# A change to a kernel

A Trainium2 kernel in raw Bass. Each change is traced through the code before it is run; then its result is given, and at the end why.

## The inputs

From the reference program:

~~~python
kernel_name = 'mk_xattn_ffn_d2_seqx_r8_c143a3'
~~~

The reference program's inputs, by name, type and shape:

~~~text
x: float32 [2, 256, 128]
ctx_1024: float32 [2, 512, 128]
mask_BxS2_bf1: bool [2, 512]
L0_xattn_Wq: float32 [128, 128]
L0_xattn_Wk: float32 [128, 128]
L0_xattn_Wv: float32 [128, 128]
L0_xattn_Wo: float32 [128, 128]
L0_xattn_bo: float32 [128]
L0_ffn_W_router: float32 [128, 8]
L0_ffn_b_router: float32 [8]
L0_ffn_W1: float32 [8, 128, 512]
L0_ffn_b1: float32 [8, 512]
L0_ffn_W2: float32 [8, 512, 128]
L0_ffn_b2: float32 [8, 128]
L1_xattn_cos: float32 [512, 32]
L1_xattn_sin: float32 [512, 32]
L1_xattn_ln_lat_g: float32 [128]
L1_xattn_ln_lat_b: float32 [128]
L1_xattn_ln_ctx_g: float32 [128]
L1_xattn_ln_ctx_b: float32 [128]
L1_xattn_Wq: float32 [128, 1024]
L1_xattn_Wkv: float32 [128, 2048]
L1_xattn_Wo: float32 [1024, 128]
L1_xattn_bo: float32 [128]
L1_ffn_weight: float32 [128, 128]
L1_ffn_bias: float32 [128]
~~~

## The kernel

This version passes the check below. Parts that the changes do not touch are left out, as marked.

~~~python
import math
from contextlib import ExitStack
import numpy as np
import concourse.bass as bass
from concourse import mybir
P = 128
B, S, S2, D = 2, 256, 512, 128
T, C = B * S, B * S2
TT, CT = T // P, C // P
QT, KT = S // P, S2 // P
H = 16
DK0 = D // H
DK1 = 64
PAIRS = H // 2
G = H // 4
E, FF, FT = 8, 4 * D, 4
NPART = 3
ROWS = NPART * NPART * DK0
MASK_ROW = ROWS
MAX_ROW = 96
NEG = 1.0e10
EPS = 1e-5
CLIP = 11.0
RING = 8
UNITS = B * H
ONE_ONE = float(np.uint32(0x3F803F80).view(np.float32))
MAGIC = 1.5 * 2.0 ** 23
def build(nc, a, out):
    f32, bf16, u8 = mybir.dt.float32, mybir.dt.bfloat16, mybir.dt.uint8
    ALU, ACT, AX = mybir.AluOpType, mybir.ActivationFunctionType, mybir.AxisListType
    ctx = ExitStack()
    with ctx:
        def sb(name, shape, dt=f32):
            return ctx.enter_context(nc.sbuf_tensor(name, shape, dt))
        def sem(name):
            return ctx.enter_context(nc.semaphore(name))
        k_scr = nc.dram_tensor("k_scr", (B, NPART, P, S2), bf16, kind="Internal").ap()
        q_scr = nc.dram_tensor("q_scr", (B, NPART, P, S), bf16, kind="Internal").ap()
        m_scr = nc.dram_tensor("m_scr", (NPART, C), bf16, kind="Internal").ap()
        reg_k = sb("reg_k", [P, 8192])
        Ks = reg_k[:, :].bitcast(bf16).rearrange("p (b h t) -> p b h t", b=B, h=H)
# ... lines 42 to 46 left out
        prob = reg_p[:, :].rearrange("p (r n) -> p r n", r=RING)
# ... lines 48 to 53 left out
        kf = reg_z[:, 0:1024]
        qf = reg_z[:, 1024:1536]
        res = reg_z[:, 1536:2048]
# ... lines 57 to 65 left out
        w1 = sb("w1", [P, E, FF])
        w2 = sb("w2", [P, E, FT, D])
        wv1 = reg_p[:, 7168:8192]
        wo1 = w1[:, 0:2, :].rearrange("p e (a d) -> p (e a) d", a=PAIRS // 2)
        v1 = sb("v1", [P, CT, H * DK1])
        v0 = sb("v0", [P, CT, H, DK0 + 1])
        ctx_tok = sb("ctx_tok", [P, CT, D])
# ... lines 73 to 77 left out
        yT = sb("yT", [P, T])
        l0w = sb("l0w", [P, 4, D])
        wk1 = sb("wk1", [P, 2 * G, P])
        sums = ctxT[:, :].rearrange("p (r q) -> p r q", r=4)
        cosT = sb("cosT", [P, S2])
        half_sums = cosT[:, :].rearrange("p (k q) -> p k q", k=2)
        sinT = sb("sinT", [P, S2])
        maskb = sb("maskb", [P, C], u8)
        mask16 = sb("mask16", [16, C // 16], u8)
        mval = sb("mval", [16, 2, C // 16])
        mpart = sb("mpart", [16, NPART, C // 16], bf16)
# ... lines 89 to 100 left out
        onesb = sb("onesb", [NPART, P], bf16)
        scr1 = sb("scr1", [P, 1])
        st = sb("st", [P, CT, 6])
# ... lines 104 to 123 left out
        st2 = [ctx.enter_context(nc.psum_tensor(f"st{i}", [P, 1024], f32)) for i in range(2)]
        b4, b5, b6, b7 = (ctx.enter_context(nc.psum_tensor(f"b{i}", [P, 512], f32)) for i in (4, 5, 6, 7))
        bank = [st2[0][:, 0:512], st2[0][:, 512:1024], st2[1][:, 0:512], st2[1][:, 512:1024],
                b4[:, :], b5[:, :], b6[:, :], b7[:, :]]
# ... lines 128 to 130 left out
        consts = sem("consts")
        pool_step = sem("pool_step")
        stats = sem("stats")
        pow_done = sem("pow_done")
        dve_step = sem("dve_step")
        normed = sem("normed")
        tr = sem("tr")
        k0_ps, q0_ps, v0_ps = sem("k0_ps"), sem("q0_ps"), sem("v0_ps")
        q0_f, v0_sb = sem("q0_f"), sem("v0_sb")
        parts = sem("parts")
        mparts = sem("mparts")
        scr = [sem(f"scr{b}") for b in range(B)]
        scr_m = sem("scr_m")
        stack = [sem(f"stack{b}") for b in range(B)]
        stack_m = sem("stack_m")
        ctxn = sem("ctxn")
        v1_ps, v1_sb = sem("v1_ps"), sem("v1_sb")
# ... lines 148 to 150 left out
        max_rows = [sem(f"max_rows{q}") for q in range(2 * B)]
        st_ps, st_exp = sem("st_ps"), sem("st_exp")
        clipped, summed = sem("clipped"), sem("summed")
        pv0, o0_sb = sem("pv0"), sem("o0_sb")
        yT_sb = sem("yT_sb")
        rt_lg, rt_ex, rt_w, x_b2 = sem("rt_lg"), sem("rt_ex"), sem("rt_w"), sem("x_b2")
        h_ps, h_sb, y_ps, y_acc = sem("h_ps"), sem("h_sb"), sem("y_ps"), sem("y_acc")
        kp_ps, rot_m, rkey_sb = sem("kp_ps"), sem("rot_m"), sem("rkey_sb")
        rkey_out = [sem(f"rkey_out{i}") for i in range(2)]
        xbias, x_new = sem("xbias"), sem("x_new")
        q1_sb, latT_sb = sem("q1_sb"), sem("latT_sb")
        pv1, o1_sb = sem("pv1"), sem("o1_sb")
        sc_ps, sc_sb = sem("sc_ps"), sem("sc_sb")
        qz_sb, qz_ps, qzT_sb, f_ps, fin = (sem(n) for n in ("qz_sb", "qz_ps", "qzT_sb", "f_ps", "fin"))
        stored = sem("stored")
        block = ctx.enter_context(nc.Block())
        order = []
        maxima = [("mx", q, i) for q in range(2 * B) for i in range(H)]
        def next_maxima(n):
            for _ in range(min(n, len(maxima))):
                order.append(maxima.pop(0))
                if order[-1][2] == H - 1:
                    order.append(("mt", order[-1][1]))
        for i in range(CT):
            next_maxima(2)
            order.append(("v1", CT + i))
        next_maxima(8)
        tail = [[("t1", b * QT), ("t1", b * QT + 1), ("t2", b), ("wo", b), ("yt", b), ("rt", b), ("wt", b), ("b2", b)]
                for b in range(B)]
        left = list(tail[0])
        for u in range(UNITS):
            order.append(("st", u))
            next_maxima(2)
            if u % 4 == 1 and u > 4:
                order.append(("pv", u // 4 - 1))
            if u >= H + 3 and left:
                order.append(left.pop(0))
        order.append(("pv", 2 * G - 1))
        order += left
        order.append(("hid", 0))
        left = list(tail[1])
        for n in range(B * E):
            if n + 1 < B * E:
                order.append(("hid", n + 1))
            if n % 2 == 1:
                order.append(("kp", n // 2))
            order.append(("yy", n))
            if n == E - 1:
                order.append(("ln1", 0))
            if n < E:
                order.append(left.pop(0))
            if n == E + 1:
                order.append(("l1t", 0))
            if E + 2 <= n < E + 6:
                order.append(("q1", 0, n - E - 2))
        for u in range(UNITS):
            order.append(("s1", u))
            if u % 2 == 1 and u >= 3:
                order.append(("o1", u // 2 - 1))
            if u == 0:
                order.append(("ln1", 1))
            if u == 4:
                order.append(("l1t", 1))
            if 6 <= u < 10:
                order.append(("q1", 1, u - 6))
            if u == H + 4:
                order.append(("w1o", 0))
        order += [("o1", UNITS // 2 - 1), ("w1o", 1)]
        misc = {}
        norm = {}
        for item in order:
            if item[0] in ("mt", "t1", "t2", "wo", "yt", "rt", "wt", "b2", "kp", "l1t", "q1", "w1o"):
                misc[item] = len(misc) + 1
            if item[0] in ("wo", "ln1", "w1o"):
                norm[item] = 3 + sum(2 if k[0] == "ln1" else 1 for k in norm)
        @block.sync
        def _(sp):
            def load(dst, src, s):
                sp.dma_start(dst, src).then_inc(s, 16)
            load(x[:, :, :], a["x"].rearrange("t p d -> p t d"), in_x)
            load(ctxT[:, :], a["ctxT"], in_ctxT)
            load(l0w[:, :, :], a["l0w"].rearrange("n p d -> p n d"), in_w0)
            load(maskb[:, :], a["mask"].broadcast_to([P, C]), in_mask)
            load(mask16[:, :], a["mask"].rearrange("a (p n) -> (a p) n", p=16), in_mask)
            load(ctx_tok[:, :, :], a["ctx"].rearrange("t p d -> p t d"), in_ctx)
            load(wv1, a["wv1"], in_wv)
            sp.wait_ge(mparts, 1)
            sp.dma_start(m_scr.rearrange("j (p n) -> p j n", p=16), mpart[:, :, :]).then_inc(scr_m, 16)
            for b in range(B):
                kp = kparts if b == 0 else kparts1
                qp = qparts if b == 0 else qparts1
                sp.wait_ge(parts, b + 1)
                sp.dma_start(k_scr[b].rearrange("j p t -> p j t"), kp).then_inc(scr[b], 16)
                sp.dma_start(q_scr[b].rearrange("j p t -> p j t"), qp).then_inc(scr[b], 16)
                if b == 0:
                    sp.wait_ge(consts, 2)
                    for c in range(B):
                        sp.dma_start(Ks[MAX_ROW:MAX_ROW + NPART, c, :, :].rearrange("j h (k n) -> j (h k) n", n=P),
                                     onesb[:, None, :].broadcast_to([NPART, H * KT, P])).then_inc(stack_m, 16)
                sp.wait_ge(scr[b], 32)
                for i in range(NPART):
                    r = i * NPART * DK0
                    sp.dma_start(Ks[r:r + NPART * DK0, b, :, :],
                                 k_scr[b].rearrange("j (d h) t -> (j d) h t", h=H)).then_inc(stack[b], 16)
                    for j in range(NPART):
                        sp.dma_start(Qs[r + j * DK0:r + (j + 1) * DK0, b, :, :],
                                     q_scr[b, i].rearrange("(d h) t -> d h t", h=H)).then_inc(stack[b], 16)
                if b == 0:
                    sp.wait_ge(scr_m, 16)
                    for c in range(B):
                        for j in range(NPART):
                            sp.dma_start(Ks[MASK_ROW + j:MASK_ROW + j + 1, c, :, :],
                                         m_scr[j:j + 1, c * S2:(c + 1) * S2].rearrange("j (o t) -> j o t", o=1)
                                         .broadcast_to([1, H, S2])).then_inc(stack_m, 16)
            for q in range(2 * B):
                b, h0 = q // 2, 8 * (q % 2)
                sp.wait_ge(mt_parts, q + 1)
                for t in range(QT):
                    for j in range(NPART):
                        sp.dma_start(Qs[MAX_ROW + j:MAX_ROW + j + 1, b, h0:h0 + 8, t * P:(t + 1) * P],
                                     maxpart[t * 8:(t + 1) * 8, q, j, :]).then_inc(max_rows[q], 16)
            sp.wait_ge(tr, 3)
            sp.dma_start(wq1, a["wq1"]).then_inc(in_wq, 16)
            sp.wait_ge(st_ps, UNITS)
            for n in range(B * G):
                b, g = n // G, n % G
                sp.wait_ge(rkey_sb, 2 * (n + 1))
                for part in range(2):
                    for j in range(4):
                        head = 4 * g + j
                        r = 64 * (head % 2) + 32 * part
                        sp.dma_start(kT1[r:r + 32, b, head // 2, :],
                                     rkey[32 * j:32 * j + 32, 2 * (n % 2) + part, :]).then_inc(rkey_out[n % 2], 16)
            sp.wait_ge(h_ps, B * E * FT)
            sp.dma_start(wo1, a["wo1"].rearrange("(a p) d -> p a d", p=P)).then_inc(in_wo, 16)
            sp.wait_ge(fin, 1)
            sp.dma_start(out.rearrange("t p d -> p t d"), qz[:, :, :]).then_inc(stored, 16)
            sp.wait_ge(stored, 16)
        @block.gpsimd
        def _(pool):
            steps = [0]
            def link(ins):
                steps[0] += 1
                ins.then_inc(pool_step, 1)
                pool.wait_ge(pool_step, steps[0])
            nc.gpsimd.memset(mhalf[:, :], -0.5)
            nc.gpsimd.memset(ones[:, :], 1.0)
            nc.gpsimd.memset(onesb[:, :], 1.0)
            nc.gpsimd.memset(tri[:, :, :], 1.0)
            link(nc.gpsimd.memset(ident[:, :], 0.0))
            link(nc.gpsimd.affine_select(out=ident[:, :], in_=ident[:, :], compare_op=ALU.not_equal, fill=1.0,
                                         base=0, pattern=[[-1, P]], channel_multiplier=1))
            link(nc.gpsimd.tensor_copy(identb[:, :], ident[:, :]))
            nc.gpsimd.affine_select(out=tri[:, :, :], in_=tri[:, :, :], compare_op=ALU.is_ge, fill=0.0,
                                    base=-1, pattern=[[1, E], [-1, E]], channel_multiplier=0).then_inc(consts, 1)
            powers = [0]
            def power(tiles):
                powers[0] += 1
                pool.wait_ge(stats, powers[0])
                nc.gpsimd.tensor_tensor(rstd[:, 0:tiles], ve[:, 0:tiles], mhalf[:, :].broadcast_to([P, tiles]),
                                        ALU.pow).then_inc(pow_done, 1)
            power(TT)
            pool.wait_ge(pow_done, 1)
            link(nc.gpsimd.memset(reg_q[64:128, :], ONE_ONE))
            link(nc.gpsimd.memset(v0[:, :, :, DK0:DK0 + 1], 1.0))
            nc.gpsimd.memset(reg_k[64:128, :], 0.0).then_inc(consts, 1)
            pool.wait_ge(consts, 2)
            power(CT)
            pool.wait_ge(in_small, 16 * 8)
            nc.gpsimd.tensor_tensor(xb[:, :, :], x[:, :, :], bias0[:, None, :].broadcast_to([P, TT, D]),
                                    ALU.add).then_inc(xbias, 1)
            for item in order:
                kind = item[0]
                if kind == "wo":
                    power(QT)
                elif kind == "ln1":
                    b = item[1]
                    power(QT)
                    power(QT)
                    pool.wait_ge(x_new, B + b + 1)
                    nc.gpsimd.tensor_tensor(xb[:, b * QT:(b + 1) * QT, :], x[:, b * QT:(b + 1) * QT, :],
                                            bias1[:, None, :].broadcast_to([P, QT, D]), ALU.add).then_inc(xbias, 1)
                elif kind == "kp":
                    n = item[1]
                    pool.wait_ge(rot_m, n + 1)
                    if n >= 2:
                        pool.wait_ge(rkey_out[n % 2], 16 * 8 * (n // 2))
                    q4 = 4 * (n % 2)
                    nc.gpsimd.tensor_tensor(rkey[:, 2 * (n % 2), :], rot[:, q4, :], rot[:, q4 + 1, :],
                                            ALU.subtract).then_inc(rkey_sb, 1)
                    nc.gpsimd.tensor_tensor(rkey[:, 2 * (n % 2) + 1, :], rot[:, q4 + 2, :], rot[:, q4 + 3, :],
                                            ALU.add).then_inc(rkey_sb, 1)
                elif kind == "s1":
                    u = item[1]
                    pool.wait_ge(clipped, u + 1)
                    if u:
                        pool.wait_ge(summed, u)
                    p4 = prob[:, u % RING, :].rearrange("p (k q) -> p k q", k=KT)
                    link(nc.gpsimd.tensor_tensor(half_sums, p4[:, 0:2, :], p4[:, 2:4, :], ALU.add))
                    if u >= 4:
                        pool.wait_ge(pv1, (u - 4) // 2 + 1)
                    nc.gpsimd.tensor_tensor(sums[:, u % 4, :], half_sums[:, 0, :], half_sums[:, 1, :],
                                            ALU.add).then_inc(summed, 1)
                elif kind == "w1o":
                    b = item[1]
                    power(QT)
                    pool.wait_ge(x_new, 2 * B + b + 1)
                    nc.gpsimd.tensor_tensor(xb[:, b * QT:(b + 1) * QT, :], x[:, b * QT:(b + 1) * QT, :],
                                            bias2[:, None, :].broadcast_to([P, QT, D]), ALU.add).then_inc(xbias, 1)
        @block.scalar
        def _(act):
            def load(dst, src, s):
                act.dma_start(dst, src).then_inc(s, 16)
            load(lncol[:, :], a["lncol"], in_cols)
            for dst, name in ((bias0, "bias0"), (bias1, "bias1"), (bias2, "bias2"), (brow, "brow")):
                load(dst[:, :], a[name].broadcast_to([P, dst.shape[1]]), in_small)
            load(wr[:, :], a["wr"], in_small)
            load(b1[:, :, :], a["b1"], in_small)
            load(b2[:, :], a["b2"], in_small)
            load(wf[:, :], a["wf"], in_small)
            for q in range(4):
                load(cosT[32 * q:32 * q + 32, :], a["cosT"], in_rope)
                load(sinT[32 * q:32 * q + 32, :], a["sinT"], in_rope)
            load(wk1[:, :, :], a["wk1"].rearrange("p (n c) -> p n c", n=2 * G), in_wk)
            load(w1[:, :, :], a["w1"].rearrange("e p f -> p e f"), in_w1)
            load(w2[:, :, :, :], a["w2"].rearrange("e (f p) d -> p e f d", p=P), in_w2)
            def values(n):
                act.wait_ge(v1_ps, n + 1)
                nc.scalar.activation(v1[:, n // 2, 512 * (n % 2):512 * (n % 2) + 512], bank[n % 4],
                                     ACT.Copy).then_inc(v1_sb, 1)
            act.wait_ge(q0_ps, 1)
            nc.scalar.activation(qf, bank[6], ACT.Copy, scale=1.0 / math.sqrt(DK0)).then_inc(q0_f, 1)
            for i in range(2):
                act.wait_ge(v0_ps, i + 1)
                nc.scalar.activation(v0[:, 4 * i:4 * i + 4, :, 0:DK0],
                                     bank[2 + i].rearrange("p (c h d) -> p c h d", c=4, h=H),
                                     ACT.Copy).then_inc(v0_sb, 1)
            act.wait_ge(in_cols, 16)
            for i in range(2):
                act.wait_ge(tr, 2 + i)
                nc.scalar.activation(ctxT[:, 512 * i:512 * i + 512], bank[i], ACT.Identity,
                                     scale=lncol[:, 2:3], bias=lncol[:, 3:4]).then_inc(ctxn, 1)
            for n in range(CT):
                values(n)
            for item in order:
                kind = item[0]
                if kind == "v1":
                    values(item[1])
                elif kind == "st":
                    u = item[1]
                    act.wait_ge(st_ps, u + 1)
                    if u >= RING:
                        act.wait_ge(pv0, u // 4 - 1)
                    nc.scalar.activation(prob[:, u % RING, :], st2[u % 2][:, :], ACT.Exp).then_inc(st_exp, 1)
                elif kind == "rt":
                    b = item[1]
# ... lines 407 to 429 left out
                elif kind == "s1":
                    u = item[1]
                    act.wait_ge(st_ps, UNITS + u + 1)
                    if u >= RING:
                        act.wait_ge(pv1, u // 2 - 3)
                        act.wait_ge(summed, u - RING + 1)
                    elif u == 0:
                        act.wait_ge(rkey_sb, 2 * B * G)
# ... lines 438 to 440 left out
                    nc.scalar.activation(prob[:, u % RING, :], st2[u % 2][:, :], ACT.Exp,
                                         scale=DK1 ** -0.5).then_inc(st_exp, 1)
        @block.vector
        def _(dve):
            steps = [0]
            def link(ins):
                steps[0] += 1
                ins.then_inc(dve_step, 1)
                dve.wait_ge(dve_step, steps[0])
            norms = [0]
            def layer_norm(dst, src, first, tiles):
                norms[0] += 1
                for t in range(tiles):
                    last = nc.vector.bn_stats(st[:, t, :], src[:, first + t, :])
                link(last)
                for t in range(tiles):
                    last = nc.vector.bn_aggr(mv[:, t, :], st[:, t, :])
                link(last)
                nc.vector.tensor_scalar_add(ve[:, 0:tiles], mv[:, 0:tiles, 1], EPS).then_inc(stats, 1)
                dve.wait_ge(pow_done, norms[0])
                for t in range(tiles):
                    last = nc.vector.tensor_scalar(dst[:, first + t, :], src[:, first + t, :], mv[:, t, 0:1],
                                                   rstd[:, t:t + 1], ALU.subtract, ALU.mult)
                last.then_inc(normed, 1)
            def split(dst, src, tmp):
                link(nc.vector.tensor_copy(dst[0], src))
                link(nc.vector.tensor_tensor(tmp, src, dst[0], ALU.subtract))
                link(nc.vector.tensor_copy(dst[1], tmp))
                return nc.vector.tensor_tensor(dst[2], tmp, dst[1], ALU.subtract)
            def take(item):
                dve.wait_ge(misc_ps, misc[item])
            dve.wait_ge(in_x, 16)
            layer_norm(y, x, 0, TT)
            dve.wait_ge(in_mask, 32)
            link(nc.vector.tensor_scalar(mval[:, 0, :], mask16[:, :], NEG, NEG, ALU.mult, ALU.subtract))
            split([mpart[:, j, :] for j in range(NPART)], mval[:, 0, :], mval[:, 1, :]).then_inc(mparts, 1)
            for b in range(B):
                dve.wait_ge(k0_ps, b + 1)
                last = nc.vector.tensor_tensor(kf[:, b * S2:(b + 1) * S2], bank[4 + b],
                                               maskb[:, b * S2:(b + 1) * S2], ALU.mult)
            link(last)
            dve.wait_ge(tr, 1)
            nc.vector.tensor_copy(yT[:, :], bank[7]).then_inc(yT_sb, 1)
            for b in range(B):
                kp = kparts if b == 0 else kparts1
                qp = qparts if b == 0 else qparts1
                split([kp[:, j, :] for j in range(NPART)], kf[:, b * S2:(b + 1) * S2], res)
                if b == 0:
                    dve.wait_ge(q0_f, 1)
                split([qp[:, j, :] for j in range(NPART)], qf[:, b * S:(b + 1) * S], res2).then_inc(parts, 1)
                if b == 0:
                    dve.wait_ge(in_ctx, 16)
                    layer_norm(ctx_tok, ctx_tok, 0, CT)
            nc.vector.memset(bank[6], 0.0).then_inc(o0_sb, 1)
            mx = 0
            for item in order:
                kind = item[0]
                if kind == "mx":
                    _, q, i = item
                    mx += 1
                    dve.wait_ge(mx_ps, mx)
                    nc.vector.tensor_reduce(nmax[:, q, i % 2, i // 2:i // 2 + 1], bank[4 + mx % 2], AX.X, ALU.max,
                                            negate=True).then_inc(mx_done, 1)
                elif kind == "mt":
                    q = item[1]
                    take(item)
                    src = bank[7][0:H, 0:P]
                    dst = maxpart[:, q, :, :]
                    link(nc.vector.tensor_copy(dst[:, 0, :], src))
                    nc.vector.tensor_tensor(maxres[:, :], src, dst[:, 0, :], ALU.subtract).then_inc(misc_done, 1)
                    dve.wait_ge(misc_done, misc[item])
                    link(nc.vector.tensor_copy(dst[:, 1, :], maxres[:, :]))
                    nc.vector.tensor_tensor(dst[:, 2, :], maxres[:, :], dst[:, 1, :], ALU.subtract).then_inc(mt_parts, 1)
                elif kind == "pv":
                    g = item[1]
                    dve.wait_ge(pv0, g + 1)
                    if g == 0:
                        dve.wait_ge(stack[1], 16 * 12)
                    nc.vector.tensor_copy(o0[:, g, :], bank[6][:, 0:S]).then_inc(o0_sb, 1)
                elif kind == "t1":
                    t = item[1]
                    take(item)
                    o = bank[7].rearrange("p (h c) -> p h c", h=H)
                    link(nc.vector.reciprocal(rs0[:, t, :], o[:, :, DK0]))
                    nc.vector.tensor_tensor(on0[:, t, :, :], o[:, :, 0:DK0],
                                            rs0[:, t, :, None].broadcast_to([P, H, DK0]), ALU.mult).then_inc(misc_done, 1)
                elif kind == "t2":
                    b = item[1]
                    take(item)
                    nc.vector.tensor_copy(oT0[:, b * S:(b + 1) * S], bank[7][:, 0:S]).then_inc(misc_done, 1)
                elif kind in ("wo", "w1o"):
# ... lines 532 to 537 left out
                    nc.vector.tensor_copy(scr1[:, 0:1], x[:, b * QT, 0:1]).then_inc(x_new, 1)
                    layer_norm(y, x, b * QT, QT)
                elif kind == "yt":
                    b = item[1]
                    take(item)
                    nc.vector.tensor_copy(yT[:, b * S:(b + 1) * S], bank[7][:, 0:S]).then_inc(misc_done, 1)
                elif kind == "rt":
                    b = item[1]
                    r = slice(b * QT, (b + 1) * QT)
                    take(item)
                    nc.vector.tensor_tensor(lg[:, r, :], bank[7][:, 0:QT * E].rearrange("p (t e) -> p t e", t=QT),
                                            brow[:, None, :].broadcast_to([P, QT, E]), ALU.add).then_inc(misc_done, 1)
                    dve.wait_ge(misc_done, misc[item])
                    nc.vector.tensor_reduce(top[:, r], lg[:, r, :], AX.X, ALU.max)
# ... lines 552 to 557 left out
                    nc.vector.tensor_tensor(lg[:, r, :], lg[:, r, :], top[:, r, None].broadcast_to([P, QT, E]),
                                            ALU.subtract).then_inc(rt_lg, 1)
                    link(nc.vector.tensor_tensor(eq[:, :, :, :], eq[:, :, :, :],
                                                 tri[:, None, :, :].broadcast_to([P, QT, E, E]), ALU.mult))
# ... lines 562 to 568 left out
                    nc.vector.tensor_tensor(wgt[:, r, :], wgt[:, r, :], top[:, r, None].broadcast_to([P, QT, E]),
                                            ALU.mult).then_inc(rt_w, 1)
                elif kind == "wt":
                    b = item[1]
# ... lines 573 to 594 left out
                elif kind == "kp":
                    n = item[1]
                    if n == 0:
                        dve.wait_ge(in_rope, 16 * 8)
                    if n >= 2:
                        dve.wait_ge(rkey_sb, 2 * (n - 1))
                    q4 = 4 * (n % 2)
                    take(item)
                    nc.vector.tensor_tensor(rot[:, q4 + 1, :], bank[7], sinT[:, :], ALU.mult)
                    nc.vector.tensor_tensor(rot[:, q4 + 2, :], bank[7], cosT[:, :], ALU.mult).then_inc(misc_done, 1)
                    nc.vector.tensor_tensor(rot[:, q4, :], bank[6], cosT[:, :], ALU.mult)
                    nc.vector.tensor_tensor(rot[:, q4 + 3, :], bank[6], sinT[:, :], ALU.mult).then_inc(rot_m, 1)
                elif kind == "ln1":
                    b = item[1]
# ... lines 609 to 611 left out
                elif kind == "s1":
                    u = item[1]
                    dve.wait_ge(st_exp, UNITS + u + 1)
                    nc.vector.tensor_scalar(prob[:, u % RING, :], prob[:, u % RING, :], math.exp(-CLIP),
                                            math.exp(CLIP), ALU.max, ALU.min).then_inc(clipped, 1)
                elif kind == "o1":
# ... lines 618 to 620 left out
                    nc.vector.tensor_tensor(oT1[:, n % PAIRS, (n // PAIRS) * S:(n // PAIRS + 1) * S],
                                            bank[4 + n % 2][:, 0:S], rs1[:, n % 2, :], ALU.mult).then_inc(o1_sb, 1)
                    if n == 3:
                        nc.vector.tensor_reduce(sc[:, 1:2], wf[:, :], AX.X, ALU.add,
# ... lines 625 to 647 left out
            nc.vector.scalar_tensor_tensor(out=qz[:, :, :], in0=bank[6].rearrange("p (t d) -> p t d", t=TT),
                                           scalar=sc[:, 7:8], in1=xb[:, :, :], op0=ALU.mult, op1=ALU.add).then_inc(fin, 1)
        @block.tensor
        def _(pe):
            def mm(o, l, r, start=True, stop=True):
                return nc.tensor.matmul(o, l, r, start=start, stop=stop)
            def transposes(src, first, tiles, dst):
                for t in range(tiles):
                    last = nc.tensor.transpose(dst[:, t * P:(t + 1) * P], src[:, first + t, :], ident[:, :])
                return last
            def values(n):
                if n >= 4:
                    pe.wait_ge(v1_sb, n - 3)
                mm(bank[n % 4], ctxT[:, (n // 2) * P:(n // 2 + 1) * P],
                   wv1[:, 512 * (n % 2):512 * (n % 2) + 512]).then_inc(v1_ps, 1)
            def free(item):
                if misc[item] > 1:
                    pe.wait_ge(misc_done, misc[item] - 1)
            pe.wait_ge(in_w0, 16)
            pe.wait_ge(in_ctxT, 16)
            for b in range(B):
                mm(bank[4 + b], l0w[:, 1, :], ctxT[:, b * S2:(b + 1) * S2]).then_inc(k0_ps, 1)
            pe.wait_ge(consts, 1)
            pe.wait_ge(normed, 1)
            transposes(y, 0, TT, bank[7]).then_inc(tr, 1)
            for i in range(2):
                for c in range(4):
                    ct = 4 * i + c
                    last = mm(bank[2 + i][:, c * D:(c + 1) * D], ctxT[:, ct * P:(ct + 1) * P], l0w[:, 2, :])
                last.then_inc(v0_ps, 1)
            pe.wait_ge(yT_sb, 1)
            mm(bank[6], l0w[:, 0, :], yT[:, :]).then_inc(q0_ps, 1)
            pe.wait_ge(normed, 2)
            for i in range(2):
                transposes(ctx_tok, 4 * i, 4, bank[i]).then_inc(tr, 1)
            pe.wait_ge(in_wv, 16)
            pe.wait_ge(v0_sb, 2)
            pe.wait_ge(ctxn, 2)
# ... lines 686 to 688 left out
            for item in order:
# ... lines 690 to 694 left out
                elif kind == "mx":
                    _, q, i = item
                    b, h, t = q // 2, 8 * (q % 2) + i // 2, i % 2
                    if q % 2 == 0 and i == 0:
                        pe.wait_ge(stack[b], 16 * 12)
                        pe.wait_ge(stack_m, 16 * 8)
                    mx += 1
                    if mx > 2:
                        pe.wait_ge(mx_done, mx - 2)
                    mm(bank[4 + mx % 2], Qs[0:MAX_ROW, b, h, t * P:(t + 1) * P], Ks[0:MAX_ROW, b, h, :]).then_inc(mx_ps, 1)
                elif kind == "mt":
                    q = item[1]
                    pe.wait_ge(mx_done, (q + 1) * H)
                    nc.tensor.transpose(bank[7][0:H, 0:P], nmax[:, q, :, :].rearrange("p t h -> p (t h)"),
                                        ident[:, :]).then_inc(misc_ps, 1)
                elif kind == "st":
                    u = item[1]
                    b, h = u // H, u % H
                    if u % 8 == 0:
                        pe.wait_ge(max_rows[u // 8], 16 * 6)
                    if u == 0:
                        pe.wait_ge(v1_sb, 2 * CT)
                    if u >= 2:
                        pe.wait_ge(st_exp, u - 1)
                    for k in range(KT):
                        last = mm(st2[u % 2][:, k * S:(k + 1) * S], Ks[:, b, h, k * P:(k + 1) * P], Qs[:, b, h, :])
                    last.then_inc(st_ps, 1)
                elif kind == "pv":
                    g = item[1]
                    b = g // G
                    pe.wait_ge(st_exp, 4 * g + 4)
                    pe.wait_ge(o0_sb, g + 1)
                    for k in range(KT):
                        for j in range(4):
                            u = 4 * g + j
                            last = mm(bank[6][32 * j:32 * j + DK0 + 1, 0:S], v0[:, b * KT + k, u % H, :],
                                      prob[:, u % RING, k * S:(k + 1) * S], start=(k == 0), stop=(k == KT - 1))
                    last.then_inc(pv0, 1)
                elif kind == "t1":
                    t = item[1]
                    b, half = t // QT, t % QT
                    pe.wait_ge(o0_sb, G * (b + 1) + 1)
                    for g in range(G):
                        last = nc.tensor.transpose(bank[7][:, g * P:(g + 1) * P],
                                                   o0[:, b * G + g, half * P:(half + 1) * P], ident[:, :])
                    last.then_inc(misc_ps, 1)
                elif kind == "t2":
                    b = item[1]
                    for t in range(QT):
                        last = nc.tensor.transpose(bank[7][:, t * P:(t + 1) * P],
                                                   on0[:, b * QT + t, :, :].rearrange("p h d -> p (h d)"), ident[:, :])
                    last.then_inc(misc_ps, 1)
                elif kind == "wo":
                    b = item[1]
                    for t in range(QT):
                        last = mm(bank[7][:, t * D:(t + 1) * D], oT0[:, (b * QT + t) * P:(b * QT + t + 1) * P], l0w[:, 3, :])
                    last.then_inc(misc_ps, 1)
                elif kind in ("yt", "l1t"):
# ... lines 753 to 755 left out
                elif kind == "rt":
                    b = item[1]
                    pe.wait_ge(in_small, 16 * 8)
                    for t in range(QT):
                        last = mm(bank[7][:, t * E:(t + 1) * E], yT[:, (b * QT + t) * P:(b * QT + t + 1) * P], wr[:, :])
                    last.then_inc(misc_ps, 1)
                elif kind == "wt":
# ... lines 763 to 772 left out
                elif kind == "hid":
                    n = item[1]
                    b, e = n // E, n % E
                    if n == 0:
                        pe.wait_ge(st_exp, UNITS)
                        pe.wait_ge(in_w1, 16)
                    if n % E == 0:
                        pe.wait_ge(misc_done, misc[("yt", b)])
                    for f in range(FT):
                        if n >= 1:
                            pe.wait_ge(h_sb, (n - 1) * FT + f + 1)
                        mm(bank[f][:, 0:S], w1[:, e, f * P:(f + 1) * P], yT[:, b * S:(b + 1) * S]).then_inc(h_ps, 1)
                elif kind == "yy":
                    n = item[1]
                    b, e = n // E, n % E
                    if n == 0:
                        pe.wait_ge(in_w2, 16)
                        pe.wait_ge(mx_done, UNITS * QT)
                    if n >= 2:
# ... lines 792 to 798 left out
                elif kind == "kp":
                    n = item[1]
                    b, g = n // G, n % G
                    if n == 0:
                        pe.wait_ge(in_wk, 16)
                        pe.wait_ge(o0_sb, B * G + 1)
                    else:
                        pe.wait_ge(rot_m, n)
# ... lines 807 to 818 left out
                elif kind == "s1":
# ... lines 820 to 829 left out
                    if u >= 2:
                        pe.wait_ge(st_exp, UNITS + u - 1)
                    for k in range(KT):
                        last = mm(st2[u % 2][:, k * S:(k + 1) * S], kT1[64 * e:64 * e + 64, b, p, k * P:(k + 1) * P],
# ... lines 834 to 853 left out
                elif kind == "w1o":
                    b = item[1]
                    if b == 0:
                        pe.wait_ge(in_wo, 16)
                        pe.wait_ge(sc_sb, 1)
                        mm(bank[6][:, 0:1], ones[:, :], sc[:, 1:2]).then_inc(sc_ps, 1)
                    pe.wait_ge(o1_sb, PAIRS * (b + 1))
                    for t in range(QT):
# ... lines 862 to 869 left out
            pe.wait_ge(sc_sb, 3)
            mm(bank[7][:, 0:1], ones[0:1, :], sc[0:1, 1:2]).then_inc(sc_ps, 1)
            pe.wait_ge(qz_sb, 1)
            for t in range(TT):
# ... lines 874 to 879 left out
def kernel(**inputs):
# ... lines 881 to 904 left out
    aps = {n: nc.dram_tensor("in_" + n, a.shape, mybir.dt.from_np(a.dtype), kind="ExternalInput").ap()
           for n, a in arrays.items()}
    out = nc.dram_tensor("out_0", (TT, P, D), mybir.dt.float32, kind="ExternalOutput").ap()
# ... lines 908 to 911 left out
~~~

## The check

Each version is built for the chip and then run in the instruction-level simulator with its race detector on. The run must end, and the outputs must be finite and agree with the reference within bounds. A version can fail by a data race, a semaphore race, a deadlock, NaN or inf, wrong values, a read of memory that it has not written, or a refusal by the build. The simulator fills memory that was never written with NaN and refuses most reads of bytes that still belong to an earlier tile.

## Change 1, to the kernel above

~~~diff
--- before.py
+++ after.py
@@ -169,8 +169,10 @@
         def next_maxima(n):
             for _ in range(min(n, len(maxima))):
                 order.append(maxima.pop(0))
-                if order[-1][2] == H - 1:
-                    order.append(("mt", order[-1][1]))
+                if order[-1][2] == 1 and order[-1][1]:
+                    order.append(("mt", order[-1][1] - 1))
+            if order[-1][0] == "st" and ("mt", 2 * B - 1) not in order:
+                order.append(("mt", 2 * B - 1))
         for i in range(CT):
             next_maxima(2)
             order.append(("v1", CT + i))
@@ -180,12 +182,15 @@
         left = list(tail[0])
         for u in range(UNITS):
             order.append(("st", u))
-            next_maxima(2)
-            if u % 4 == 1 and u > 4:
-                order.append(("pv", u // 4 - 1))
+            next_maxima(1)
+            if u > 4 and u % 4:
+                order.append(("pv", u // 4 - 1, u % 4 - 1))
+            next_maxima(1)
+            if u > 4 and u % 4 == 3:
+                order.append(("pv", u // 4 - 1, 3))
             if u >= H + 3 and left:
                 order.append(left.pop(0))
-        order.append(("pv", 2 * G - 1))
+        order += [("pv", 2 * G - 1, k) for k in range(KT)]
         order += left
         order.append(("hid", 0))
         left = list(tail[1])
@@ -230,23 +235,27 @@
             load(x[:, :, :], a["x"].rearrange("t p d -> p t d"), in_x)
             load(ctxT[:, :], a["ctxT"], in_ctxT)
             load(l0w[:, :, :], a["l0w"].rearrange("n p d -> p n d"), in_w0)
+            load(ctx_tok[:, :, :], a["ctx"].rearrange("t p d -> p t d"), in_ctx)
+            load(mask16[:, :], a["mask"].rearrange("a (p n) -> (a p) n", p=16), in_mask)
             load(maskb[:, :], a["mask"].broadcast_to([P, C]), in_mask)
-            load(mask16[:, :], a["mask"].rearrange("a (p n) -> (a p) n", p=16), in_mask)
-            load(ctx_tok[:, :, :], a["ctx"].rearrange("t p d -> p t d"), in_ctx)
-            load(wv1, a["wv1"], in_wv)
             sp.wait_ge(mparts, 1)
             sp.dma_start(m_scr.rearrange("j (p n) -> p j n", p=16), mpart[:, :, :]).then_inc(scr_m, 16)
+            sp.wait_ge(consts, 2)
+            for c in range(B):
+                sp.dma_start(Ks[MAX_ROW:MAX_ROW + NPART, c, :, :].rearrange("j h (k n) -> j (h k) n", n=P),
+                             onesb[:, None, :].broadcast_to([NPART, H * KT, P])).then_inc(stack_m, 16)
+            sp.wait_ge(scr_m, 16)
             for b in range(B):
                 kp = kparts if b == 0 else kparts1
                 qp = qparts if b == 0 else qparts1
-                sp.wait_ge(parts, b + 1)
+                for j in range(NPART):
+                    sp.dma_start(Ks[MASK_ROW + j:MASK_ROW + j + 1, b, :, :],
+                                 m_scr[j:j + 1, b * S2:(b + 1) * S2].rearrange("j (o t) -> j o t", o=1)
+                                 .broadcast_to([1, H, S2])).then_inc(stack_m, 16)
+                sp.wait_ge(parts, 2 * b + 1)
                 sp.dma_start(k_scr[b].rearrange("j p t -> p j t"), kp).then_inc(scr[b], 16)
+                sp.wait_ge(parts, 2 * b + 2)
                 sp.dma_start(q_scr[b].rearrange("j p t -> p j t"), qp).then_inc(scr[b], 16)
-                if b == 0:
-                    sp.wait_ge(consts, 2)
-                    for c in range(B):
-                        sp.dma_start(Ks[MAX_ROW:MAX_ROW + NPART, c, :, :].rearrange("j h (k n) -> j (h k) n", n=P),
-                                     onesb[:, None, :].broadcast_to([NPART, H * KT, P])).then_inc(stack_m, 16)
                 sp.wait_ge(scr[b], 32)
                 for i in range(NPART):
                     r = i * NPART * DK0
@@ -255,13 +264,10 @@
                     for j in range(NPART):
                         sp.dma_start(Qs[r + j * DK0:r + (j + 1) * DK0, b, :, :],
                                      q_scr[b, i].rearrange("(d h) t -> d h t", h=H)).then_inc(stack[b], 16)
-                if b == 0:
-                    sp.wait_ge(scr_m, 16)
-                    for c in range(B):
-                        for j in range(NPART):
-                            sp.dma_start(Ks[MASK_ROW + j:MASK_ROW + j + 1, c, :, :],
-                                         m_scr[j:j + 1, c * S2:(c + 1) * S2].rearrange("j (o t) -> j o t", o=1)
-                                         .broadcast_to([1, H, S2])).then_inc(stack_m, 16)
+            for q in range(4):
+                load(cosT[32 * q:32 * q + 32, :], a["cosT"], in_rope)
+                load(sinT[32 * q:32 * q + 32, :], a["sinT"], in_rope)
+            load(wk1[:, :, :], a["wk1"].rearrange("p (n c) -> p n c", n=2 * G), in_wk)
             for q in range(2 * B):
                 b, h0 = q // 2, 8 * (q % 2)
                 sp.wait_ge(mt_parts, q + 1)
@@ -269,6 +275,10 @@
                     for j in range(NPART):
                         sp.dma_start(Qs[MAX_ROW + j:MAX_ROW + j + 1, b, h0:h0 + 8, t * P:(t + 1) * P],
                                      maxpart[t * 8:(t + 1) * 8, q, j, :]).then_inc(max_rows[q], 16)
+                if q == 0:
+                    load(w1[:, :, :], a["w1"].rearrange("e p f -> p e f"), in_w1)
+                elif q == 1:
+                    load(w2[:, :, :, :], a["w2"].rearrange("e (f p) d -> p e f d", p=P), in_w2)
             sp.wait_ge(tr, 3)
             sp.dma_start(wq1, a["wq1"]).then_inc(in_wq, 16)
             sp.wait_ge(st_ps, UNITS)
@@ -310,12 +320,19 @@
                 nc.gpsimd.tensor_tensor(rstd[:, 0:tiles], ve[:, 0:tiles], mhalf[:, :].broadcast_to([P, tiles]),
                                         ALU.pow).then_inc(pow_done, 1)
             power(TT)
+            pool.wait_ge(in_mask, 32)
+            link(nc.gpsimd.tensor_scalar(mval[:, 0, :], mask16[:, :], NEG, NEG, ALU.mult, ALU.subtract))
+            link(nc.gpsimd.tensor_copy(mpart[:, 0, :], mval[:, 0, :]))
+            link(nc.gpsimd.tensor_tensor(mval[:, 1, :], mval[:, 0, :], mpart[:, 0, :], ALU.subtract))
+            link(nc.gpsimd.tensor_copy(mpart[:, 1, :], mval[:, 1, :]))
+            nc.gpsimd.tensor_tensor(mpart[:, 2, :], mval[:, 1, :], mpart[:, 1, :], ALU.subtract).then_inc(mparts, 1)
             pool.wait_ge(pow_done, 1)
+            power(CT)
+            pool.wait_ge(pow_done, 2)
             link(nc.gpsimd.memset(reg_q[64:128, :], ONE_ONE))
             link(nc.gpsimd.memset(v0[:, :, :, DK0:DK0 + 1], 1.0))
             nc.gpsimd.memset(reg_k[64:128, :], 0.0).then_inc(consts, 1)
             pool.wait_ge(consts, 2)
-            power(CT)
             pool.wait_ge(in_small, 16 * 8)
             nc.gpsimd.tensor_tensor(xb[:, :, :], x[:, :, :], bias0[:, None, :].broadcast_to([P, TT, D]),
                                     ALU.add).then_inc(xbias, 1)
@@ -361,6 +378,7 @@
         def _(act):
             def load(dst, src, s):
                 act.dma_start(dst, src).then_inc(s, 16)
+            load(wv1, a["wv1"], in_wv)
             load(lncol[:, :], a["lncol"], in_cols)
             for dst, name in ((bias0, "bias0"), (bias1, "bias1"), (bias2, "bias2"), (brow, "brow")):
                 load(dst[:, :], a[name].broadcast_to([P, dst.shape[1]]), in_small)
@@ -368,12 +386,6 @@
             load(b1[:, :, :], a["b1"], in_small)
             load(b2[:, :], a["b2"], in_small)
             load(wf[:, :], a["wf"], in_small)
-            for q in range(4):
-                load(cosT[32 * q:32 * q + 32, :], a["cosT"], in_rope)
-                load(sinT[32 * q:32 * q + 32, :], a["sinT"], in_rope)
-            load(wk1[:, :, :], a["wk1"].rearrange("p (n c) -> p n c", n=2 * G), in_wk)
-            load(w1[:, :, :], a["w1"].rearrange("e p f -> p e f"), in_w1)
-            load(w2[:, :, :, :], a["w2"].rearrange("e (f p) d -> p e f d", p=P), in_w2)
             def values(n):
                 act.wait_ge(v1_ps, n + 1)
                 nc.scalar.activation(v1[:, n // 2, 512 * (n % 2):512 * (n % 2) + 512], bank[n % 4],
@@ -471,26 +483,25 @@
                 dve.wait_ge(misc_ps, misc[item])
             dve.wait_ge(in_x, 16)
             layer_norm(y, x, 0, TT)
+            dve.wait_ge(in_ctx, 16)
+            layer_norm(ctx_tok, ctx_tok, 0, CT)
+            dve.wait_ge(tr, 1)
+            nc.vector.tensor_copy(yT[:, :], bank[7]).then_inc(yT_sb, 1)
             dve.wait_ge(in_mask, 32)
-            link(nc.vector.tensor_scalar(mval[:, 0, :], mask16[:, :], NEG, NEG, ALU.mult, ALU.subtract))
-            split([mpart[:, j, :] for j in range(NPART)], mval[:, 0, :], mval[:, 1, :]).then_inc(mparts, 1)
             for b in range(B):
                 dve.wait_ge(k0_ps, b + 1)
                 last = nc.vector.tensor_tensor(kf[:, b * S2:(b + 1) * S2], bank[4 + b],
                                                maskb[:, b * S2:(b + 1) * S2], ALU.mult)
             link(last)
-            dve.wait_ge(tr, 1)
-            nc.vector.tensor_copy(yT[:, :], bank[7]).then_inc(yT_sb, 1)
             for b in range(B):
                 kp = kparts if b == 0 else kparts1
                 qp = qparts if b == 0 else qparts1
-                split([kp[:, j, :] for j in range(NPART)], kf[:, b * S2:(b + 1) * S2], res)
+                split([kp[:, j, :] for j in range(NPART)], kf[:, b * S2:(b + 1) * S2], res).then_inc(parts, 1)
                 if b == 0:
                     dve.wait_ge(q0_f, 1)
+                dve.wait_ge(parts, 2 * b + 1)
                 split([qp[:, j, :] for j in range(NPART)], qf[:, b * S:(b + 1) * S], res2).then_inc(parts, 1)
-                if b == 0:
-                    dve.wait_ge(in_ctx, 16)
-                    layer_norm(ctx_tok, ctx_tok, 0, CT)
+                dve.wait_ge(parts, 2 * b + 2)
             nc.vector.memset(bank[6], 0.0).then_inc(o0_sb, 1)
             mx = 0
             for item in order:
@@ -511,7 +522,7 @@
                     dve.wait_ge(misc_done, misc[item])
                     link(nc.vector.tensor_copy(dst[:, 1, :], maxres[:, :]))
                     nc.vector.tensor_tensor(dst[:, 2, :], maxres[:, :], dst[:, 1, :], ALU.subtract).then_inc(mt_parts, 1)
-                elif kind == "pv":
+                elif kind == "pv" and item[2] == KT - 1:
                     g = item[1]
                     dve.wait_ge(pv0, g + 1)
                     if g == 0:
@@ -720,16 +731,17 @@
                         last = mm(st2[u % 2][:, k * S:(k + 1) * S], Ks[:, b, h, k * P:(k + 1) * P], Qs[:, b, h, :])
                     last.then_inc(st_ps, 1)
                 elif kind == "pv":
-                    g = item[1]
+                    _, g, k = item
                     b = g // G
-                    pe.wait_ge(st_exp, 4 * g + 4)
-                    pe.wait_ge(o0_sb, g + 1)
-                    for k in range(KT):
-                        for j in range(4):
-                            u = 4 * g + j
-                            last = mm(bank[6][32 * j:32 * j + DK0 + 1, 0:S], v0[:, b * KT + k, u % H, :],
-                                      prob[:, u % RING, k * S:(k + 1) * S], start=(k == 0), stop=(k == KT - 1))
-                    last.then_inc(pv0, 1)
+                    if k == 0:
+                        pe.wait_ge(st_exp, 4 * g + 4)
+                        pe.wait_ge(o0_sb, g + 1)
+                    for j in range(4):
+                        u = 4 * g + j
+                        last = mm(bank[6][32 * j:32 * j + DK0 + 1, 0:S], v0[:, b * KT + k, u % H, :],
+                                  prob[:, u % RING, k * S:(k + 1) * S], start=(k == 0), stop=(k == KT - 1))
+                    if k == KT - 1:
+                        last.then_inc(pv0, 1)
                 elif kind == "t1":
                     t = item[1]
                     b, half = t // QT, t % QT
~~~

### Trace

1. The hunks in order.
 - `next_maxima`: `mt` q now follows `mx` (q+1, 1). The last `mt` is appended when the tail of `order` is an `st`.
 - Unit loop: `pv` becomes four items `(pv, g, k)`, on bank[6] and `pv0`.
 - SP: `ctx_tok` loads earlier, and `mask16` now comes before `maskb`. `wv1` leaves the queue. Ones rows and mask rows of `Ks` move. `parts` waits become 2b+1 and 2b+2. `cosT`, `sinT`, `wk1`, `w1`, `w2` arrive here.
 - Pool: the mask split (`mval`, `mpart`, `mparts`) arrives, and `power(CT)` moves ahead of the memsets.
 - ACT: `wv1` loads first, and the rope and weight loads leave.
 - DVE: the ctx layer norm and `yT` copy move ahead of `kf`, the mask split leaves, and `parts` is incremented twice per b.
 - DVE and PE `pv`: the DVE copies at k = 3 only, and PE issues one k per item.

2. Does every `mt` still come before the `st` that needs it? There are 64 maxima. The CT loop takes 16 and `next_maxima(8)` makes 24, so index 17 (q=1, i=1) places `mt 0` before `st 0`. Index 33 is the 34th, taken at u=4, so `mt 1` precedes `st 8`. Index 49 is taken at u=12, so `mt 2` precedes `st 16`. The 64th goes at u=19. At u=20 the first call has an empty loop and `order[-1]` is `("st", 20)`, so `("mt", 3)` is appended once, before `st 24`. Each `max_rows` wait (units 0, 8, 16, 24) has an earlier producer in `order`.

3. Could the delayed `mt` read overwritten maxima? `nmax[:, q, ...]` is indexed by q, so q+1 writes other bytes. PE waits `mx_done >= (q+1)*H`, and the DVE has those reductions ahead in `order`. PE can issue `mx` (q+1, 1) on `mx_done` mx−2, already satisfiable. No cycle arises.

4. `mt 3` now falls after `("t1", 0)`, popped at u=19. Both use bank[7]. `misc` is numbered from `order`, so numbering follows the new sequence; `free` waits for `misc_done` one below. Its call site lies in left-out lines 690–694. For `mt` and the items of `tail[0]` the DVE increments `misc_done` once per item in the same order, and `mt`'s self-wait on `misc[item]` remains exact.

5. Are all `pv` items made? For g=0: u=5 gives k=0, u=6 gives k=1, u=7 gives k=2 and then k=3. For g=3: u=17, 18, 19. For g=6: u=29, 30, 31. g=7 is appended with four k. Each g has four items, in ascending k.

6. Does the `prob` ring deadlock? ACT at u=8 waits `pv0 >= 1`; `pv (0,3)` sits at u=7. At u=20 it waits 4; `pv (3,3)` sits at u=19. At u=28 it waits 6; g=5 ends at u=27. PE issues all of these before the `st` concerned. `t1 0` needs `o0_sb >= 5`, that is, the copy of g=3; it is popped after `pv (3,3)` at u=19.

7. Does splitting the accumulation spoil bank[6]? Between the k items PE writes banks 0–3 (`st`) and 4–5 (`mx`). The four j groups start at partitions 0, 32, 64 and 96. The Trainium skill (PSUM page) says `first_mm` clears bits in the written bank and quadrants only, so no other start touches them. The next group's k=0 waits `o0_sb >= g+1`: the memset gives 1, the copy of g=0 gives 2, and `pv (1,0)` waits 2. The DVE's wait on `pv0 >= g+1` precedes its read. Closed.

8. DVE items with k<3 fall past the `pv` branch. The later branches printed name other kinds; the chain's end is left out.

9. SP counts: `stack_m` gets 2 ones DMAs plus 3 masks for each b, which is 8, matching `16 * 8`. `stack[b]` still gets 3·(1+3) = 12. The b=1 masks come before `wait_ge(parts, 3)` and depend only on `scr_m` and `consts`. All `Ks` writes now follow `consts >= 2`, hence the `reg_k[64:128]` memset. Rows 72–74, 96–98 and 0–71 are disjoint.

10. Does the front end wait in a ring? The SP issues x, ctx and both masks before any wait. The DVE finishes norm 1 up to `stats` 1. Pool does `power(TT)`, then waits `in_mask >= 32`, writes `mpart`, and does `power(CT)` on `stats` 2, for which the DVE needs `pow_done` 1 and `in_ctx`. Then come `consts` 2 and the SP's release. PE transposes y on `normed` 1 and `consts` 1; the DVE copies `yT` after `tr` 1; q0 follows, then ACT's `qf`. It runs forward.

11. Shared norm tiles: norm 2 writes `st` after norm 1's linked `bn_aggr`. `mv` is rewritten by later DVE work behind a link, and the Trainium skill's PSUM page calls the VectorE queue strict FIFO. `ve` is rewritten after the wait on `pow_done` 1. Pool rewrites `rstd` only after `stats` 2, raised by an instruction behind norm 1's readers, and after `pow_done` 1.

12. Pool mask chain: every producer is wrapped in `link`, which waits its own completion, so the GPSIMD page's warning about cores is met within it. The last subtract reads linked `mval[1]` and `mpart[1]` and raises `mparts`; the SP waits it. Operands are SBUF only, elementwise, with the same dtypes the DVE used. The values are 0 or −1e10, split identically. No other printed writer of `mval` remains.

13. DVE `kf`: it waits `in_mask >= 32` for both loads, then `k0_ps`, and `link(last)` precedes the splits. `parts` reaches 1, 2, 3, 4 from one engine; the SP waits 1 and 2, then 3 and 4, and k and q parts match these. DVE self-waits cover `res` and `res2`. The bank[6] memset comes after the `q0_f` wait, hence after ACT's read. `mx` reuses banks 4 and 5 only after `stack[0]`, which follows the `kf` reads.

14. Moved loads: `in_rope` gets 8 DMAs against `16 * 8`; `in_wk`, `in_w1`, `in_w2` get one each, and the consumers' waits remain. `w1` follows `mt_parts` 1 and `w2` follows 2, both well before `hid 0`, so no cycle. `wv1` lies in `reg_p[7168:8192]`, slot 7 of `prob`, written first by ACT at u=7; `st 0` already waits `v1_sb >= 2*CT`. Whether `kparts` overlaps it is in left-out lines; the load is only earlier, and no printed line writes there before.

15. Weighing: no fault follows from the printed lines. The riskiest new access is bank[6] held open across other items; it is closed by `pe.wait_ge(o0_sb, g + 1)` at k=0 and by the `pv0` increment at k=KT−1. Residual doubt sits in hidden aliases and in Pool's acceptance of the mask operations. The expectation is that the version passes.

Verdict before the run: it passes the check (chance of passing: 85 in 100).

### Result

The version passed the check.

## Why change 1 passed

A near version failed with a data race:

~~~text
RaceCondition: Serialization hazard (Pool instruction with Q7 core 4 writing SBUF partitions 64-79 then Pool instruction with Q7 core 0 writing SBUF partitions 64-79): the earlier instruction is Pool instruction #20 and engine Pool is only synchronized with Pool instructions through #18 when the current instruction issues; two Q7 cores both reading, or both writing, the same 16 SBUF partitions at the same time can corrupt data and hang the Pool engine (seen on trn2 hardware). Make the Pool engine wait for the earlier instruction's completion before it issues the current one.
Earlier instruction:
[cut]
~~~

From that version to this one:

~~~diff
--- before.py
+++ after.py
@@ -329,4 +329,5 @@
             pool.wait_ge(pow_done, 1)
             power(CT)
+            pool.wait_ge(pow_done, 2)
             link(nc.gpsimd.memset(reg_q[64:128, :], ONE_ONE))
             link(nc.gpsimd.memset(v0[:, :, :, DK0:DK0 + 1], 1.0))
~~~

The easiest place to break is Pool, where `power(CT)` now comes before the memsets. `power(CT)` writes `rstd` on all 128 partitions, so core 4 writes partitions 64–79. `nc.gpsimd.memset(reg_q[64:128, :], ONE_ONE)` starts at partition 64, so its core 0 writes those same partitions. The bytes differ, but the message's rule is about two Q7 cores both writing the same 16 partitions without a wait between them. That rule comes from the message, which says it was seen on trn2 hardware; the Trainium skill's GPSIMD page adds that consecutive Pool instructions are no barrier between cores.

`pool.wait_ge(pow_done, 2)` makes Pool wait for `power(CT)` before the memset issues. The near version differs by exactly this line. Its message has an earlier instruction whose core 4 writes 64–79 and a later one whose core 0 does: neither is named, but they are `power(CT)` and the `reg_q` memset, because the only other Pool instruction not yet waited for, the last mask subtract, covers 16 partitions.

In the kernel before the change, `power(TT)` was followed by `pool.wait_ge(pow_done, 1)` ahead of that memset, and `power(CT)` came after `pool.wait_ge(consts, 2)`. The later `reg_k[64:128, :]` memset stands behind a `link`. The simulator pass settles nothing about the chip.

The trace in hindsight. The forecast was right, but the place the near version failed was not tested: step 1 lists `power(CT)` moving ahead of the memsets, and step 12 looks at cores only within the mask chain. No step mentions `pool.wait_ge(pow_done, 2)` or asks what a start at partition 64 means for the cores.

Step 9 is false in "depend only on `scr_m` and `consts`": in SP order the b=1 mask loads also stand behind b=0's `parts` 1 and 2 and `sp.wait_ge(scr[b], 32)`.

Step 7's list of what PE writes between the k items is incomplete: items of `tail[0]` fall there too, such as `("t2", 0)` at u=21 between `pv (4,0)` and `pv (4,1)`. That one writes bank[7], but the PE lines of `wt` and `b2`, which also fall there, are not printed.

The recounted numbers in steps 2, 5 and 6 hold. Steps 4, 8 and 14 rested partly on left-out lines. The pass settles, for the simulator, step 15's doubts about hidden aliases and Pool's mask operations.

To carry over. When Pool instructions are reordered, compare the start partitions of neighbours: if one starts at 0 and the next at 64, check for a completion wait between them even though they write different buffers.
